# Input layer-norm statistics computed two tiles ahead, with one square root, reciprocal and bias step per pair of node tiles

A Trainium2 kernel in raw Bass, reviewed for correctness before it was run.

## The reference

~~~python
import numpy as np
import jax
import jax.numpy as jnp
def _softmax(x, axis=-1):
    return jax.nn.softmax(x, axis=axis)
def _gelu(x):
    return jax.nn.gelu(x, approximate=True)
def _silu(x):
    return jax.nn.silu(x)
def _sigmoid(x):
    return jax.nn.sigmoid(x)
def _layernorm(x, axis=-1, eps=1e-05):
    m = jnp.mean(x, axis=axis, keepdims=True)
    v = jnp.var(x, axis=axis, keepdims=True)
    return (x - m) / jnp.sqrt(v + eps)
def _scatter_add(tgt, idx, src, axis=0):
    return tgt.at[idx].add(src)
def _segment_sum(src, seg, n):
    return jax.ops.segment_sum(src, seg, n)
kernel_name = 'mk_gnn_ffn_d1_gnn_r16_8a17b1'
def setup_inputs(seed: int=0):
    np.random.seed(seed)
    _w = jnp.asarray
    def _rec_inputs():
        import jax
        import jax.numpy as jnp
        _gk = jax.random.key(seed)
        x = -0.0003713 + 1 * jax.random.normal(jax.random.fold_in(_gk, 1), (6250, 256), jnp.float32)
        src = jax.random.randint(jax.random.fold_in(_gk, 2), (100000,), 0, 6250, jnp.int32)
        dst = jax.random.randint(jax.random.fold_in(_gk, 3), (100000,), 0, 6250, jnp.int32)
        _o = jnp.argsort(dst, stable=True)
        src = src[_o]
        dst = dst[_o]
        return (x, src, dst)
    x, src, dst = _rec_inputs()
    def _L0_gnn_setup():
        import jax, jax.numpy as jnp
        import numpy as np
        N_NODES = 3125
        N_EDGES = 20000
        IN_DIM = 256
        HID = 256
        N_LAYERS = 4
        EPS = 1e-05
        key = jax.random.key(seed)
        ks = jax.random.split(key, 12)
        s = 0.05
        x = jax.random.normal(ks[0], (N_NODES, IN_DIM), jnp.float32)
        rows = jax.random.randint(ks[1], (N_EDGES,), 0, N_NODES, dtype=jnp.int32)
        cols = jax.random.randint(ks[2], (N_EDGES,), 0, N_NODES, dtype=jnp.int32)
        W_in = jax.random.normal(ks[3], (IN_DIM, HID), jnp.float32) * s
        b_in = jnp.zeros((HID,), jnp.float32)
        Wl = jax.random.normal(ks[4], (N_LAYERS, HID, HID), jnp.float32) * s
        bl = jnp.zeros((N_LAYERS, HID), jnp.float32)
        Wg = jax.random.normal(ks[5], (N_LAYERS, HID, HID), jnp.float32) * s
        bg = jnp.zeros((N_LAYERS, HID), jnp.float32)
        gamma = jnp.ones((N_LAYERS, HID), jnp.float32)
        beta = jnp.zeros((N_LAYERS, HID), jnp.float32)
        return {'x': x, 'rows': rows, 'cols': cols, 'W_in': W_in, 'b_in': b_in, 'Wl': Wl, 'bl': bl, 'Wg': Wg, 'bg': bg, 'gamma': gamma, 'beta': beta}
    _L0_gnn_all = _L0_gnn_setup()
    _L0_gnn_in = {k: v for k, v in _L0_gnn_all.items() if k in ('W_in', 'b_in', 'Wl', 'bl', 'Wg', 'bg', 'gamma', 'beta')}
    del _L0_gnn_all
    def _L0_ffn_setup():
        import math
        import jax, jax.numpy as jnp
        import numpy as np
        CAPACITY_FACTOR = 1.25
        TOP_K = 2
        LN_EPS = 1e-05
        def _layer_norm(x, gamma, beta):
            mu = jnp.mean(x, axis=-1, keepdims=True)
            var = jnp.var(x, axis=-1, keepdims=True)
            return (x - mu) * jax.lax.rsqrt(var + LN_EPS) * gamma + beta
        key = jax.random.key(seed)
        ks = jax.random.split(key, 4)
        B, S, D, F, E = (8, 256, 256, 512, 8)
        x = jax.random.normal(ks[0], (B, S, D), dtype=jnp.float32)
        Wr = jax.random.normal(ks[1], (D, E), dtype=jnp.float32) / np.sqrt(D)
        br = jnp.zeros((E,), jnp.float32)
        W1 = jax.random.normal(ks[2], (E, D, F), dtype=jnp.float32) / np.sqrt(D)
        b1 = jnp.zeros((E, F), jnp.float32)
        W2 = jax.random.normal(ks[3], (E, F, D), dtype=jnp.float32) / np.sqrt(F)
        b2 = jnp.zeros((E, D), jnp.float32)
        gamma = jnp.ones((D,), jnp.float32)
        beta = jnp.zeros((D,), jnp.float32)
        return {'x': x, 'Wr': Wr, 'br': br, 'W1': W1, 'b1': b1, 'W2': W2, 'b2': b2, 'gamma': gamma, 'beta': beta}
    _L0_ffn_all = _L0_ffn_setup()
    _L0_ffn_in = {k: v for k, v in _L0_ffn_all.items() if k in ('Wr', 'br', 'W1', 'b1', 'W2', 'b2', 'gamma', 'beta')}
    del _L0_ffn_all
    return {'x': x, 'src': src, 'dst': dst, 'L0_gnn_W_in': _L0_gnn_in['W_in'], 'L0_gnn_b_in': _L0_gnn_in['b_in'], 'L0_gnn_Wl': _L0_gnn_in['Wl'], 'L0_gnn_bl': _L0_gnn_in['bl'], 'L0_gnn_Wg': _L0_gnn_in['Wg'], 'L0_gnn_bg': _L0_gnn_in['bg'], 'L0_gnn_gamma': _L0_gnn_in['gamma'], 'L0_gnn_beta': _L0_gnn_in['beta'], 'L0_ffn_Wr': _L0_ffn_in['Wr'], 'L0_ffn_br': _L0_ffn_in['br'], 'L0_ffn_W1': _L0_ffn_in['W1'], 'L0_ffn_b1': _L0_ffn_in['b1'], 'L0_ffn_W2': _L0_ffn_in['W2'], 'L0_ffn_b2': _L0_ffn_in['b2'], 'L0_ffn_gamma': _L0_ffn_in['gamma'], 'L0_ffn_beta': _L0_ffn_in['beta']}
def reference(x, src, dst, L0_gnn_W_in, L0_gnn_b_in, L0_gnn_Wl, L0_gnn_bl, L0_gnn_Wg, L0_gnn_bg, L0_gnn_gamma, L0_gnn_beta, L0_ffn_Wr, L0_ffn_br, L0_ffn_W1, L0_ffn_b1, L0_ffn_W2, L0_ffn_b2, L0_ffn_gamma, L0_ffn_beta):
    import jax
    import jax.numpy as jnp
    def _L0_gnn_ref(x, rows, cols, W_in, b_in, Wl, bl, Wg, bg, gamma, beta):
        import jax, jax.numpy as jnp
        import numpy as np
        N_NODES = 3125
        N_EDGES = 20000
        IN_DIM = 256
        HID = 256
        N_LAYERS = 4
        EPS = 1e-05
        n = x.shape[0]
        deg = jax.ops.segment_sum(jnp.ones(rows.shape, x.dtype), rows, num_segments=n) + 1.0
        dinv = jax.lax.rsqrt(deg)[:, None]
        h = x @ W_in + b_in
        for l in range(Wl.shape[0]):
            h_scaled = h * dinv
            msg = jax.ops.segment_sum(h_scaled[cols], rows, num_segments=n) * dinv
            global_ctx = jnp.mean(h, axis=0) @ Wg[l] + bg[l]
            z = jax.nn.relu((h + msg) @ Wl[l] + bl[l] + global_ctx)
            mu = jnp.mean(z, axis=-1, keepdims=True)
            var = jnp.var(z, axis=-1, keepdims=True)
            h = (z - mu) * jax.lax.rsqrt(var + EPS) * gamma[l] + beta[l]
        return h
    def _L0_ffn_ref(x, Wr, br, W1, b1, W2, b2, gamma, beta):
        import math
        import jax, jax.numpy as jnp
        import numpy as np
        CAPACITY_FACTOR = 1.25
        TOP_K = 2
        LN_EPS = 1e-05
        def _layer_norm(x, gamma, beta):
            mu = jnp.mean(x, axis=-1, keepdims=True)
            var = jnp.var(x, axis=-1, keepdims=True)
            return (x - mu) * jax.lax.rsqrt(var + LN_EPS) * gamma + beta
        B, S, D = x.shape
        E = Wr.shape[1]
        N = B * S
        K = TOP_K
        logits = jnp.mean(x, axis=1) @ Wr + br
        routing_weights = jax.nn.softmax(logits, axis=-1)
        capacity = float(math.ceil(N * CAPACITY_FACTOR / E))
        expected_loads = routing_weights.sum(axis=0) * (N / B)
        scale = jnp.where(expected_loads > capacity, capacity / expected_loads, 1.0)
        routing_weights = jax.nn.softmax(routing_weights * scale, axis=-1)
        rw_tok = jnp.broadcast_to(routing_weights[:, None, :], (B, S, E)).reshape(N, E)
        top_w, top_i = jax.lax.top_k(rw_tok, K)
        top_w = jax.nn.softmax(top_w, axis=-1)
        xf = x.reshape(N, D)
        h = jax.nn.gelu(jnp.einsum('nd,edf->enf', xf, W1) + b1[:, None, :], approximate=False)
        y = jnp.einsum('enf,efd->end', h, W2) + b2[:, None, :]
        w_dense = jnp.zeros((N, E), x.dtype).at[jnp.arange(N)[:, None], top_i].add(top_w)
        out = jnp.einsum('ne,end->nd', w_dense, y).reshape(B, S, D)
        out = _layer_norm(out + x, gamma, beta)
        return out
    x = x + _L0_gnn_ref(_layernorm(x, axis=-1), src, dst, L0_gnn_W_in, L0_gnn_b_in, L0_gnn_Wl, L0_gnn_bl, L0_gnn_Wg, L0_gnn_bg, L0_gnn_gamma, L0_gnn_beta)
    x = x + _L0_ffn_ref(_layernorm(x, axis=-1)[None], L0_ffn_Wr, L0_ffn_br, L0_ffn_W1, L0_ffn_b1, L0_ffn_W2, L0_ffn_b2, L0_ffn_gamma, L0_ffn_beta)[0]
    return x
_drawn_inputs = setup_inputs
def setup_inputs(seed=0):
    import zlib
    import numpy as np
    out = dict(_drawn_inputs(seed))
    spreads = {'L0_gnn_b_in': (0.0, 0.1),
     'L0_gnn_bl': (0.0, 0.1),
     'L0_gnn_bg': (0.0, 0.1),
     'L0_gnn_gamma': (1.0, 0.2),
     'L0_gnn_beta': (0.0, 0.1),
     'L0_ffn_br': (0.0, 0.1),
     'L0_ffn_b1': (0.0, 0.436),
     'L0_ffn_b2': (0.0, 0.288),
     'L0_ffn_gamma': (1.0, 0.2),
     'L0_ffn_beta': (0.0, 0.1)}
    factors = {}
    for name, (base, spread) in spreads.items():
        noise = np.random.default_rng([zlib.crc32(name.encode()), seed]).standard_normal(out[name].shape)
        drawn = base * np.exp(spread * noise) if base else spread * noise
        out[name] = jnp.asarray(drawn.astype(out[name].dtype))
    for name, factor in factors.items():
        out[name] = (out[name] * factor).astype(out[name].dtype)
    return out
~~~

## The kernel before

This version passed the check below.

Parts that the change does not touch are left out, as marked.

~~~python
import concourse.bass as bass
from concourse import mybir
from contextlib import ExitStack
F32 = mybir.dt.float32
F16 = mybir.dt.float16
BF16 = mybir.dt.bfloat16
F8 = mybir.dt.float8e4
I32 = mybir.dt.int32
I16 = mybir.dt.int16
U32 = mybir.dt.uint32
U16 = mybir.dt.uint16
U8 = mybir.dt.uint8
ALU = mybir.AluOpType
ACT = mybir.ActivationFunctionType
AX = mybir.AxisListType.X
ds = bass.ds
P = 128
N = 6250
NE = 100000
D = 256
KC = D // P
T = -(-N // P)
LAST = N - (T - 1) * P
NB = -(-NE // P)
CH = -(-NB // P)
WIN = 18
STEP_LO, STEP_HI = 13, 17
SLOTS = STEP_HI + WIN
PAIRS = T // 2
COLS = -(-NB // WIN) * WIN
PK = 5
LANES = 11
PARTS = -(-P // LANES)
WP = -(-T * LANES // 4) * 4
HALFP = WP // 2
FIELDS = -(-T // PK)
W = PK * P
HALF = W // 2
MG = 4
MLOOP = (T - 1) // (2 * MG)
XT = 2 * MG
PLANES = 3
RING = 3
LOOP = (T - 1) // RING
LAYERS = 4
SEVEN = 7
XS = 4
assert T % SEVEN == 0
EX, FF, TOP = 8, 512, 2
FC = FF // P
PADDST = (T + 1) * P - P // 2 + 8
EPS = 1e-5
SPAN = 30000.0
ROWNORM = 16.0
CAPACITY = float(-(-N * 5 // (4 * EX)))
DIV = -(-2048 // LANES)
CONSTS = 13
SUP = RING
GR = LOOP + 1
ZSCALE = 1024.0
TINY = 1e-15
SCAN = 512
TURN_AT, PRODUCT_AT = 0, 8
GROUP = 4
STARTS = tuple(range(0, 48, GROUP)) + (47, 48)
WIDTHS = (GROUP,) * 11 + (3, 1, 1)
GROUPS = len(STARTS)
PAIRED = (0, 1) * 6 + (2, 1)
COLUMN = (0,) * 12 + (3, 0)
LOOPED = 5
PIECES = 32
ENDING = 6
OPENING = (1, 2, 3, 4, 5, 6, 0)
FIRST = (4, 5, 1, 2, 3, 6, 0)
EARLY = [c * SEVEN + k for c in FIRST[:2] for k in range(SEVEN)]
assert FIRST[:2] == (4, 5) and 4 * SEVEN * D >= T * P
FULLEST = 2040.0
BOUND_M, MEAN_M, CONTEXT_M = 29, 31, 36
PRODUCTS_AT = {"first": {4: 48, 20: "mean", 24: "context"}, "four": {4: 0, 14: 1, 24: 2, 34: 3},
               "three": {5: 0, 17: 1, 29: 2, 41: 3}, 12: {8: 44, 34: 45}, 13: {10: 46, 36: 47}}
def hold(eng, sem, value):
    eng.wait_ge(sem, value)
    eng.nop(nofuse=True)
class Steps:
    def __init__(self, eng, sem):
        self.eng, self.sem, self.base, self.k = eng, sem, 0, 0
    def at(self, base):
        self.base, self.k = base, 0
    def done(self, ins):
        ins.then_inc(self.sem, 1)
        self.k += 1
    def wait(self):
        self.eng.wait_ge(self.sem, self.base + self.k)
    def hold(self):
        hold(self.eng, self.sem, self.base + self.k)
def build(nc, x, src, dst, W_in, b_in, Wl, bl, Wg, bg, gamma, beta, Wr, br, W1, b1, W2, b2, fgamma, fbeta, out):
    assert all(e * DIV >> 11 == e // LANES for e in range(P)) and 2 * PARTS <= 24 and 2 * PAIRS == T - 1
    assert RING * LOOP == T - 1 and 2 * MG * MLOOP == T - 1 and NB <= 2 * 512 and FIELDS <= 10
    A = nc.dram_tensor("adjacency", [T, P, T, P // 4], I32).ap()
    AG = nc.dram_tensor("adjacency_general", [FIELDS * PK, PLANES, P, T + 1, P], BF16).ap()
    ctx = ExitStack()
    with ctx:
        def sb(name, shape, dt=F32):
            return ctx.enter_context(nc.sbuf_tensor(name, shape, dt))
        def sem(name):
            return ctx.enter_context(nc.semaphore(name))
        tab = sb("tab", [P, 2 * T, 2 * D], F16)
        tabf = tab[:, :, :].rearrange("p t f -> p (t f)").bitcast(F32)
        X = tabf[:, 0:T * D].rearrange("p (t f) -> p t f", f=D)
        H = tabf[:, T * D:].rearrange("p (t f) -> p t f", f=D)
# ... lines 111 to 132 left out
        first = tabf[:, 0:T * D]
        at[0] = 0
        W1_s = scratch(TOP * KC * FF, first).rearrange("p (k f) -> p k f", f=FF)
        W2_s = scratch(TOP * FC * D, first).rearrange("p (a c f) -> p a c f", a=TOP, c=FC)
        SUPW = SUP * P
# ... lines 138 to 158 left out
        RW = 10944
        region = sb("region", [P, RW])
        at[0] = 0
        def work(*shape):
            words = 1
# ... lines 164 to 167 left out
        hot_a = work(WIN * P // 2).bitcast(F16).rearrange("p (s j) -> p s j", j=WIN)
        at[0] = 0
        ghot_s = work(WIN * W // 2).bitcast(BF16).rearrange("p (j s) -> p j s", s=W)
        ghot_d = work(WIN * P // 2).bitcast(F16).rearrange("p (s j) -> p s j", j=WIN)
        gwords = work(W).bitcast(I32)
        gmasked = work(PLANES * W).bitcast(I32).rearrange("p (k s) -> p k s", s=W)
        LW = 2 * LAYERS * KC * D + 2 * D
# ... lines 175 to 177 left out
        hsum = later[:, LW - 2 * D:LW - D]
        bias = later[:, LW - D:LW]
        at[0] = 0
        masked_w = part(later, 4 * WP, LW)
        masked8 = masked_w.bitcast(U8).rearrange("p (k s b) -> p k s b", k=4, b=4)
# ... lines 183 to 187 left out
        hot_d = [hot_a, hot_b]
        at[0] = 0
        Abuf = work(GROUP * T * P // 4)
        A_s = Abuf.bitcast(F8).rearrange("p (c d m s) -> p c d m s", c=T // SEVEN, d=GROUP, s=P)
        A32_s = Abuf.bitcast(I32).rearrange("p (c d w) -> p c d w", c=T // SEVEN, d=GROUP)
        AG_s = Abuf[:, 0:(T + 1) * P // 2].bitcast(BF16).rearrange("p (m s) -> p m s", s=P)
        after_a = at[0]
        sT = work(2 * KC * GROUP * P // 2).bitcast(F16).rearrange("p (b k n) -> p b k n", b=2, k=KC)
        diag_more = work((T - T // 2) * P // 2).bitcast(F16).rearrange("p (t s) -> p t s", s=P)
# ... lines 197 to 203 left out
        own_a8 = own_a.bitcast(F8).rearrange("p (t s) -> p t s", s=P)
        assert at[0] <= RW and bg_at + LAYERS * D <= own_at
        gT = region[:, after_a:after_a + RING * SUPW].rearrange("p (b n) -> p b n", n=SUPW)
        gx = Abuf[:, 0:2 * TOP * FC * SUPW].bitcast(F16).rearrange("p (b a f n) -> p b a f n", b=2, a=2, n=SUPW)
        Wsq = region[:, bg_at:bg_at + KC * D].rearrange("p (k f) -> p k f", k=KC)
        mean_s = sb("mean_s", [P, KC, P])
        xnb = sb("xnb", [P, D])
        xnT = sb("xnT", [P, KC, P])
        iota = sb("iota", [P, P], F16)
# ... lines 213 to 222 left out
        valid = sb("valid", [P, T])
        eps_c = sb("eps_c", [P, 1])
        half_c = sb("half_c", [P, 1])
        Win_s = sb("Win_s", [P, KC, D])
# ... lines 227 to 242 left out
        y_scale = sb("y_scale", [P, 1])
        idle_gelu = sb("idle_gelu", [1, 1])
        bad = sb("bad", [P, 1])
        flag = sb("flag", [1, 1], I32)
        degp = sb("degp", [P, T])
        root = sb("root", [P, T])
        dinv = sb("dinv", [P, T])
        gmax = sb("gmax", [P, 2 * LAYERS])
        bound = sb("bound", [P, LAYERS])
        upscale = sb("upscale", [P, LAYERS])
        c_back = sb("c_back", [P, LAYERS * T])
        c_layer = sb("c_layer", [P, LAYERS])
        c_node = sb("c_node", [P, T])
        wbound = sb("wbound", [P, LAYERS + 1])
        s_scale = sb("s_scale", [P, 1])
        s_back = sb("s_back", [P, 1])
        wscale = sb("wscale", [P, LAYERS])
        c_write = sb("c_write", [P, LAYERS * T])
        nmax = sb("nmax", [P, 2])
        nstd = sb("nstd", [P, 1])
        mv_all = sb("mv_all", [P, T, 2])
        rstd_all = sb("rstd_all", [P, T])
        st = sb("st", [P, 6])
        mv = sb("mv", [P, 2])
        mv2 = sb("mv2", [P, 2])
        drel = [sb(f"drel{b}", [P, WIN], F16) for b in range(2)]
        xst = sb("xst", [P, 6])
        xmv = sb("xmv", [P, 2])
        xsd = sb("xsd", [P, 1])
        xrs = sb("xrs", [P, 1])
        xnb_bias = sb("xnb_bias", [P, 1])
        sd = sb("sd", [P, 1])
        rs = sb("rs", [P, 1])
        sd2 = sb("sd2", [P, 1])
        Wr_s = sb("Wr_s", [P, KC, EX])
        br_s = sb("br_s", [1, EX])
        mcol = sb("mcol", [P, KC])
        ra = sb("ra", [1, 12, EX])
        rscal = sb("rscal", [1, 3, 4])
        topi = sb("topi", [1, EX], U32)
        topw = sb("topw", [P, TOP])
        b1_s = sb("b1_s", [P, TOP, FC])
        fgam = sb("fgam", [P, D])
        fbet = sb("fbet", [P, D])
        bank = [ctx.enter_context(nc.psum_tensor(f"bank{i}", [P, 512], F32)) for i in range(8)]
        T3 = [bank[i][:, 0:D].rearrange("p (k n) -> p k n", k=KC) for i in range(8)]
        sums = [[bank[0], bank[1]], [bank[2], bank[3]], [bank[6], bank[7]]]
        def diag_of(t):
            return diag_s[:, t, :] if t < T // 2 else diag_more[:, t - T // 2, :]
        raw_set = sem("raw_set")
        edges_in = sem("edges_in")
        wts_in = sem("wts_in")
        x0_in = sem("x0_in")
        x_in = [sem(f"x_in{c}") for c in range(MLOOP)]
        const_set = sem("const_set")
        pool_step = sem("pool_step")
        dve_setup = sem("dve_setup")
        raw_cast = sem("raw_cast")
# ... lines 301 to 328 left out
        dve_x = sem("dve_x")
        xvar_ready = sem("xvar_ready")
        xstd_ready = sem("xstd_ready")
        xscale_ready = sem("xscale_ready")
        xn_ready = sem("xn_ready")
        xnT_done = sem("xnT_done")
        xnT_copied = sem("xnT_copied")
# ... lines 336 to 394 left out
        sel_ready = sem("sel_ready")
        g_scale_set = sem("g_scale_set")
        w1_in = [sem(f"w1_in{a}") for a in range(TOP)]
        b2_in = sem("b2_in")
        w2_in = sem("w2_in")
        w1_high = sem("w1_high")
        w1_split = sem("w1_split")
        w2_high = sem("w2_high")
        w2_split = sem("w2_split")
        ew_ready = sem("ew_ready")
        xf_ready = sem("xf_ready")
        xfT_done = sem("xfT_done")
        xfT_copied = sem("xfT_copied")
        xfT_split = sem("xfT_split")
        g_high = sem("g_high")
        g_split = sem("g_split")
        up_done = sem("up_done")
        gelu_done = sem("gelu_done")
        down_done = sem("down_done")
        y_taken = sem("y_taken")
        dve_ffn = sem("dve_ffn")
        fvar_ready = sem("fvar_ready")
        pool_ffn = sem("pool_ffn")
        frstd_ready = sem("frstd_ready")
        out_ready = sem("out_ready")
        out_out = [sem(f"out_out{u}") for u in range(RING)]
        block = ctx.enter_context(nc.Block())
        CX = 2
        CT = 6
        CE = 4
        CF = 8
        OUT_PER = [16 * (LOOP + 1), 16 * LOOP, 16 * LOOP]
        def spans(f):
            return f * PK, min(PK, T - f * PK)
        def looped_groups(eng, step, l, i0, i1):
            with eng.Fori(i0, i1) as i:
                for h in range(2):
                    step(l * GROUPS + (2 * i + h), l * T + (2 * GROUP * i + GROUP * h), 2 * i + h,
                         2 * GROUP * i + GROUP * h, h, GROUP, 0)
        def chunk_order(g, begin=OPENING):
            order = list(begin)
            for k in range(1, g + 1):
                mine = sorted(set((STARTS[k] + d) // SEVEN for d in range(WIDTHS[k])))
                order = [c for c in order if c not in mine] + mine
            return order
        def one_group(step, l, g):
            step(l * GROUPS + g, l * T + STARTS[g], g, STARTS[g], PAIRED[g], WIDTHS[g], COLUMN[g])
        def rows(t):
            return P if t < T - 1 else LAST
        def in_group(i):
            return min(SUP, T - i * SUP) if 0 <= i < GR else 0
        def tiles3(eng, step):
            with eng.Fori(0, LOOP) as i:
                for u in range(RING):
                    step(i * RING + u, i, u, P)
            step(T - 1, LOOP, 0, LAST)
        def columns_all(step):
            step(0, 0, 0)
            for i in range(MLOOP):
                for k in range(1, 2 * MG + 1):
                    step(i * (2 * MG) + k, k, i)
# ... lines 456 to 468 left out
        def _(sp):
# ... lines 470 to 484 left out
            sp.wait_ge(raw_set, 2)
            sp.dma_start(X[:, 0, :], x[0:P, :]).then_inc(x0_in, 16)
            sp.dma_start(Win_s[:], W_in.rearrange("(k p) f -> p k f", p=P)).then_inc(wts_in, 16)
            sp.dma_start(bin_s[:], b_in.rearrange("(o f) -> o f", o=1).to_broadcast([P, D])).then_inc(wts_in, 16)
            for c in range(MLOOP):
                t, n = 1 + c * XT, XT if c < MLOOP - 1 else XT - 1
                sp.dma_start(X[:, t:t + n, :], x[t * P:(t + n) * P, :].rearrange("(t p) f -> p t f", p=P)).then_inc(x_in[c], 16)
            sp.dma_start(X[0:LAST, T - 1, :], x[(T - 1) * P:N, :]).then_inc(x_in[MLOOP - 1], 16)
            for s, v in ((gam, gamma), (bet, beta), (blg, bl)):
                sp.dma_start(s[:], v.rearrange("(o l) f -> o l f", o=1).to_broadcast([P, LAYERS, D])).then_inc(wts_in, 16)
# ... lines 495 to 498 left out
            def write(h, m0, slot, width):
                sp.wait_ge(staged, m0 + width + 1)
                sp.dma_start(A[:, :, ds(m0, width), :].rearrange("t p m s -> p t (m s)"),
                             stage32[h][:, :, slot:slot + width, :].rearrange("p t m s -> p t (m s)")).then_inc(a_written[h], 16)
            with sp.Fori(0, MLOOP - 1) as i:
                for h in range(2):
                    write(h, i * (2 * MG) + h * MG, 0, MG)
# ... lines 506 to 508 left out
            def load(gi, g, t0, w, c):
                sp.dma_start(A32_s[:, c, 0:w, :],
                             A[ds(t0, w), :, c * SEVEN:(c + 1) * SEVEN, :].rearrange("d p m s -> p d (m s)")
                             ).then_inc(a_in[c], 16)
            sp.wait_ge(a_written[0], 16 * (MLOOP + 1))
            sp.wait_ge(a_written[1], 16 * MLOOP)
            sp.wait_ge(hot_used, T * WIN)
            for c in FIRST[:2]:
# ... lines 517 to 522 left out
            def fast():
                def load_group(l, g, begin):
                    for c in chunk_order(g - 1 if g else GROUPS - 1, begin):
                        sp.wait_ge(a_used[c], l * GROUPS + g)
                        load(l * GROUPS + g, g, STARTS[g], WIDTHS[g], c)
                sp.sem_inc(weights_asked, 1)
                sp.wait_ge(a_written[1], 16 * (MLOOP + 2))
                load(0, 0, 0, GROUP, FIRST[2])
                sp.wait_ge(a_written[0], 16 * (MLOOP + 2))
                load(0, 0, 0, GROUP, FIRST[3])
                own_blocks()
# ... lines 534 to 540 left out
            def general():
                sp.wait_ge(a_written[0], 16 * (MLOOP + 2))
                sp.wait_ge(a_written[1], 16 * (MLOOP + 2))
                def planes(n, m, g):
                    sp.wait_ge(g_staged, n + 2)
# ... lines 546 to 589 left out
        def _(pool):
# ... lines 591 to 626 left out
            def again(t, u, r):
                hold(pool, x1_ready, t + 1)
                nc.gpsimd.dma_start(xb[0:r, u, :], x[ds(t * P, r), :]).then_inc(x2_in[u], 16)
            with pool.Fori(0, T // XS) as i:
# ... lines 631 to 633 left out
            def rsqrt(t):
                r = rows(t)
                hold(pool, fvar_ready, t + 1)
                nc.gpsimd.tensor_scalar(sd[0:r, :], mv[0:r, 1:2], EPS, 1.0, ALU.add, ALU.mult).then_inc(pool_ffn, 1)
                hold(pool, pool_ffn, t + 1)
                nc.gpsimd.tensor_tensor(rs[0:r, :], sd[0:r, :], half_c[0:r, :], ALU.pow).then_inc(frstd_ready, 1)
            for t in range(T):
                rsqrt(t)
        @block.vector
        def _(dve):
# ... lines 644 to 649 left out
            dve.sem_inc(out_ready, SUP)
            own.done(v.memset(eps_c[:], EPS))
            own.done(v.memset(before[:], 0.0))
            dve.wait_ge(edges_in, 96)
# ... lines 654 to 691 left out
            own.done(v.scalar_tensor_tensor(out=src_w, in0=part_int[:], scalar=float(LANES - P), in1=srcf[:],
                                            op0=ALU.mult, op1=ALU.add))
            own.wait()
            own.done(v.tensor_scalar(lane[:], field[:], 11, None, ALU.logical_shift_right))
            own.wait()
            own.done(v.scalar_tensor_tensor(out=src_col, in0=lane[:], scalar=float(-LANES), in1=src_w,
                                            op0=ALU.mult, op1=ALU.add))
            own.done(v.tensor_scalar(field[:], lane[:], 2, 127, ALU.mult, ALU.add))
            own.wait()
            own.done(v.tensor_scalar(src_w.bitcast(I32), field[:], 23, None, ALU.logical_shift_left))
            own.wait()
            own.done(v.tensor_scalar(mean_last[:], mean_w[:], valid[:, T - 1:T], None, ALU.mult))
            own.wait()
            x_own = Steps(dve, dve_x)
            def freed(m, slot):
                q = m // 2 - 1
                return 2 * q * WIN + (slot + 1 if slot < STEP_LO else WIN + min(slot - STEP_LO, WIN - 1) + 1)
            def relative(m):
                start = dve.value_load(starts[0:1, m:m + 1], min_val=0, max_val=COLS - WIN)
                v.tensor_scalar(drel[m % 2][:], dstf[:, ds(start, WIN)], tile_base[:, m:m + 1], None,
                                ALU.subtract).then_inc(drel_ready, 1)
            def hot_rows(m):
                if m > 1:
                    dve.wait_ge(hot_used, (m - 1) * WIN)
                dve.wait_ge(drel_ready, m + 1)
                v.tensor_tensor(hot_d[m % 2], rep[:], drel[m % 2][:].unsqueeze(1).to_broadcast([P, P, WIN]),
                                ALU.is_equal).then_inc(hot_d_ready, 1)
            first_block = [None]
            def hots(m, k, i):
                x_own.at(m * CX)
                if m % 2 == 0:
                    first_block[0] = dve.value_load(starts[0:1, m:m + 1], min_val=0,
                                                    max_val=COLS - (SLOTS if m < T - 1 else WIN))
                if m == 0:
                    relative(0)
                slots = range(WIN) if m % 2 == 0 else range(WIN, SLOTS)
                for at, j in enumerate(slots):
                    if m > 1:
                        dve.wait_ge(hot_used, freed(m, j))
                    v.tensor_scalar(hot_s[:, j, :], iota_w[:, 0:WP], src_col[:, ds(first_block[0] + j, 1)],
                                    src_w[:, ds(first_block[0] + j, 1)], ALU.is_equal, ALU.mult).then_inc(hot_ready, 1)
                    if m == 0 and at == 0:
                        hot_rows(0)
                    if at == 1:
                        dve.wait_ge(x_in[i] if k else x0_in, 32 if k and i == MLOOP - 1 else 16)
                        x_own.done(v.bn_stats(xst[:], X[:, m, :]))
                    if at == 2:
                        x_own.hold()
                        v.bn_aggr(xmv[:], xst[:]).then_inc(xvar_ready, 1)
                    if k and at == 6:
                        mask(m - 1, (k - 1) % 2)
                    if m < T - 1 and at == 9:
                        relative(m + 1)
                    if at == 10:
                        dve.wait_ge(xstd_ready, m + 1)
                        if k:
                            dve.wait_ge(xn_ready, m)
                        x_own.done(v.reciprocal(xrs[:], xsd[:]))
                    if at == 11:
                        x_own.wait()
                        v.tensor_scalar(xnb_bias[:], xmv[:, 0:1], xrs[:], -1.0, ALU.mult, ALU.mult).then_inc(xscale_ready, 1)
                    if m < T - 1 and at == 12:
                        hot_rows(m + 1)
                assert x_own.k == CX
            def mask(m, a):
                dve.wait_ge(words_ready, m + 2)
                dve.wait_ge(staged, m + 1)
                for s in range(4):
                    v.tensor_scalar(masked16[:, s, :], words16[:, a, :], 2 * s, 0x0303, ALU.logical_shift_right,
                                    ALU.bitwise_and).then_inc(masks_ready, 1)
            columns_all(hots)
            dve.wait_ge(wts_in, WTS)
            dve.wait_ge(hot_used, (T - 1) * WIN)
            v.tensor_tensor(Wsq, Win_s[:], Win_s[:], ALU.mult).then_inc(wsq_set, 1)
            own.done(v.tensor_reduce(gmax[:], layer_rows[:, LAYERS:3 * LAYERS, :], AX, ALU.max, apply_absolute_value=True))
            own.done(v.tensor_reduce(nmax[:, 1:2], bin_s[:], AX, ALU.max, apply_absolute_value=True))
            mask(T - 1, (T - 1) % 2)
            dve.wait_ge(a_written[0], 16 * (MLOOP + 1))
            dve.wait_ge(deg_done, T)
            for f in range(PARTS - ENDING, PARTS):
                n = min(LANES, P - f * LANES)
                dve.wait_ge(masks_ready, 4 * (T - 1) + f % 4 + 1)
                counts = masked8[:, f % 4, 0:T * LANES, f // 4].rearrange("p (t s) -> p t s", s=LANES)
                v.tensor_copy(stage[0][:, :, 0, f * LANES:f * LANES + n], counts[:, :, 0:n], saturate=False).then_inc(last_staged, 1)
            dve.wait_ge(masks_ready, 4 * T)
            own.wait()
            own.done(v.scalar_tensor_tensor(out=bound[:, 1:LAYERS], in0=gmax[:, 0:LAYERS - 1], scalar=ROWNORM,
                                            in1=gmax[:, LAYERS:2 * LAYERS - 1], op0=ALU.mult, op1=ALU.add))
            dve.wait_ge(norms_done, 1)
            v.reduce_max(nmax[:, 0:1], bank[2][:, 0:D], AX).then_inc(sqrt_asked, 1)
            dve.wait_ge(sqrt_done, 1)
# ... lines 783 to 786 left out
            own.wait()
            own.done(v.reciprocal(upscale[:], bound[:]))
            own.wait()
            def scales(steps, k):
                v.tensor_scalar(degp[:], bank[6][:, 0:T], 1.0, None, ALU.add).then_inc(sqrt_asked, 1)
                dve.wait_ge(sqrt_done, k)
                steps.done(v.reciprocal(dinv[:], root[:]))
                steps.wait()
                steps.done(v.tensor_scalar(c_write[:, 0:T], dinv[:], upscale[:, 0:1], None, ALU.mult))
# ... lines 796 to 805 left out
            v.tensor_scalar(flag[:], bank[4][0:1, 0:1], float(NE), None, ALU.not_equal).then_inc(flag_set, 1)
            def low(n, to, h, at, made):
                dve.wait_ge(made, n + 1)
                v.scalar_tensor_tensor(out=tab[:, to, D:2 * D], in0=h, scalar=c_write[:, ds(at, 1)],
                                       in1=tab[:, to, 0:D], op0=ALU.mult, op1=ALU.subtract).then_inc(tab_ready, 1)
            def add_rows(t, h):
# ... lines 812 to 890 left out
            own.wait()
            v.reciprocal(wscale[:], wbound[:, 0:LAYERS]).then_inc(wscale_set, 1)
            dve.wait_ge(s_rooted, 2)
            own.done(v.tensor_scalar(s_back[:], s_back[:], 2.02, None, ALU.mult))
# ... lines 895 to 935 left out
            def one(l, n0, last):
# ... lines 937 to 950 left out
                def norm(n, t, g, d, between=None):
# ... lines 952 to 963 left out
                    tile_own.hold()
                    v.bn_aggr(mv[:], st[:]).then_inc(var_ready, 1)
                    if between:
                        between()
# ... lines 968 to 1105 left out
            def g_low(i, f):
                q, w = i * TOP * FC + f, in_group(i) * P if in_group(i) == SUP else LAST
                dve.wait_ge(g_high, q + 1)
                v.scalar_tensor_tensor(out=gx[:, i % 2, 1, f, 0:w], in0=gT[:, q % RING, 0:w],
                                       scalar=g_scale[:, f // FC:f // FC + 1], in1=gx[:, i % 2, 0, f, 0:w], op0=ALU.mult,
                                       op1=ALU.subtract).then_inc(g_split, 1)
            def gathered(t):
                u, r = t % SUP, rows(t)
                dve.wait_ge(down_done, t + 1)
                v.scalar_tensor_tensor(out=Zg[0:r], in0=bank[5 + u][0:r, 0:D], scalar=y_scale[0:r, :],
                                       in1=xf_s[0:r, t % (4 * SUP), :], op0=ALU.mult, op1=ALU.add).then_inc(y_taken, 1)
                hold(dve, y_taken, t + 1)
                own.done(v.bn_stats(st[0:r, :], Zg[0:r]))
                own.hold()
                v.bn_aggr(mv[0:r, :], st[0:r, :]).then_inc(fvar_ready, 1)
            def result(t):
                i, u, r = t // SUP, t % SUP, rows(t)
# ... lines 1123 to 1142 left out
            own.wait()
            own.done(v.reciprocal(e_most[:, 0:1], e_most[:, 1:2]))
            own.wait()
            v.scalar_tensor_tensor(out=g_scale[:], in0=topw[:], scalar=e_most[:, 0:1], in1=e_sel[:, :, 4], op0=ALU.mult,
# ... lines 1147 to 1217 left out
            for i in range(GR + 1):
                ffn(i)
        @block.scalar
        def _(act):
            a = nc.scalar
            act.sem_inc(scan_done, 2)
            for s in (staged, words_ready, g_words, g_staged):
                act.sem_inc(s, 1)
            def unpack(m, k, i, between=None, parts=PARTS):
                h, slot = k // MG % 2, k % MG
                if slot == 0:
                    act.wait_ge(a_written[h], 16 * (i + k // (2 * MG) + 1))
                    act.wait_ge(deg_done, m + 1)
                for f in sorted(range(parts), key=lambda f: f % 4):
                    n = min(LANES, P - f * LANES)
                    if f < 4:
                        hold(act, masks_ready, m * 4 + f + 1)
                    counts = masked8[:, f % 4, 0:T * LANES, f // 4].rearrange("p (t s) -> p t s", s=LANES)
                    ins = a.activation(stage[h][:, :, slot, f * LANES:f * LANES + n], counts[:, :, 0:n], ACT.Copy,
                                       saturate=False)
                    if between and f == 1:
                        between()
                ins.then_inc(staged, 1)
            def h0(t):
                hold(act, in_mm, t + 1)
                a.activation(X[:, t, :], bank[7][:, 0:D], ACT.Copy).then_inc(h0_ready, 1)
            def extract(m, k, i):
                act.wait_ge(xvar_ready, m + 1)
                a.activation(xsd[:], xmv[:, 1:2], ACT.Sqrt, bias=eps_c[:]).then_inc(xstd_ready, 1)
                if k:
                    act.wait_ge(xnT_done, m)
                    a.activation(xnT[:], T3[4], ACT.Copy).then_inc(xnT_copied, 1)
                    unpack(m - 1, k - 1, i)
                hold(act, xscale_ready, m + 1)
                a.activation(xnb[:], X[:, m, :], ACT.Identity, scale=xrs[:], bias=xnb_bias[:]).then_inc(xn_ready, 1)
                if k:
                    h0(m - 1)
                act.wait_ge(hot_used, (m + 1) * WIN)
                for half in range(2):
                    ins = a.activation(words[:, k % 2, half * HALFP:(half + 1) * HALFP],
                                       bank[k % 2 * 2 + half][:, 0:HALFP], ACT.Copy)
                ins.then_inc(words_ready, 1)
            columns_all(extract)
            def last_rows():
                act.wait_ge(xnT_done, T)
                a.activation(xnT[:], T3[4], ACT.Copy).then_inc(xnT_copied, 1)
            unpack(T - 1, 2 * MG, MLOOP - 1, last_rows, PARTS - ENDING)
            h0(T - 1)
            act.wait_ge(sqrt_asked, 1)
            a.activation(nstd[:], nmax[:, 0:1], ACT.Sqrt).then_inc(sqrt_done, 1)
            def general():
                act.wait_ge(a_written[0], 16 * (MLOOP + 2))
                act.wait_ge(a_written[1], 16 * (MLOOP + 2))
                def word(n, m, g):
                    act.wait_ge(g_used, (n + 1) * COLS + WIN)
                    act.wait_ge(g_masked, n + 1)
                    for half in range(2):
                        ins = a.activation(gwords[:, half * HALF:(half + 1) * HALF], bank[half][:, 0:HALF], ACT.Copy)
                    ins.then_inc(g_words, 1)
                    act.wait_ge(g_masked, n + 2)
                    act.wait_ge(g_written, (n + 1) * (16 * PLANES))
                    act.wait_ge(g_deg, n + 1)
# ... lines 1280 to 1283 left out
                act.wait_ge(sqrt_asked, 3)
                a.activation(root[:], degp[:], ACT.Sqrt).then_inc(sqrt_done, 1)
                act.wait_ge(scales_set, 2)
                for t in EARLY:
                    a.activation(tab[:, T + t, 0:D], X[:, t, :], ACT.Copy, scale=c_write[:, t:t + 1]).then_inc(high_again, 1)
            act.wait_ge(sqrt_asked, 2)
            a.activation(root[:], degp[:], ACT.Sqrt).then_inc(sqrt_done, 1)
            def high(n, to, h, at, asked, done):
                act.wait_ge(asked, n + 1)
                a.activation(tab[:, to, 0:D], h, ACT.Copy, scale=c_write[:, ds(at, 1)]).then_inc(done, 1)
            act.wait_ge(a_written[0], 16 * (MLOOP + 1))
            act.wait_ge(a_written[1], 16 * (MLOOP + 2))
            act.wait_ge(scales_set, 1)
            def first_high(t):
                a.activation(tab[:, T + t, 0:D], X[:, t, :], ACT.Copy, scale=c_write[:, ds(t, 1)]).then_inc(hi0_ready, 1)
            with act.Fori(4, 6) as i:
                for k in range(SEVEN):
                    first_high(i * SEVEN + k)
            f = read_flag(act)
            with act.If(f == 1):
                general()
            act.wait_ge(a_written[0], 16 * (MLOOP + 2))
            with act.Fori(1, 4) as i:
                for k in range(SEVEN):
# ... lines 1308 to 1311 left out
            act.wait_ge(wsum_done, 1)
            a.activation(s_back[:], bank[6][:, LAYERS:LAYERS + 1], ACT.Sqrt).then_inc(s_rooted, 1)
            act.wait_ge(s_rooted, 1)
            a.activation(s_back[:], s_back[:], ACT.Sqrt).then_inc(s_rooted, 1)
            act.wait_ge(mean_done, 1)
            a.activation(mean_s[:], T3[5], ACT.Copy).then_inc(mean_copied, 1)
            act.wait_ge(wscale_set, 1)
            for l in range(LAYERS):
                a.activation(Wx[:, 0, l, :, :], Wl_s[:, l, :, :], ACT.Copy, scale=wscale[:, l:l + 1]).then_inc(whi_done, 1)
            def mean_copy(l):
                act.wait_ge(mean_done, l + 1)
                a.activation(mean_s[:], T3[5], ACT.Copy).then_inc(mean_copied, 1)
            act.wait_ge(wx_ready, 1)
            def spread(t):
                act.wait_ge(var2_ready, t + 1)
                a.activation(sd2[:], mv_all[:, t, 1:2], ACT.Sqrt, bias=eps_c[:]).then_inc(std2_ready, 1)
            def one(l, n0, last):
                there = (l & 1) * T
# ... lines 1330 to 1332 left out
                def high_sums(gi, free, pair, w, col):
# ... lines 1334 to 1336 left out
                    for k in range(KC):
                        a.activation(sT[:, 0, k, col * P:(col + w) * P], sums[pair][k][:, 0:w * P], ACT.Copy,
                                     scale=s_scale[:]).then_inc(s_high, 1)
                def norm(n, t, between=None):
                    if last and not (isinstance(t, int) and t == 0):
                        spread(t - 1)
                    act.wait_ge(var_ready, n + 2)
                    a.activation(sd[:], mv[:, 1:2], ACT.Sqrt, bias=eps_c[:]).then_inc(std_ready, 1)
                    if between:
                        between()
# ... lines 1347 to 1383 left out
            def xf(t):
                r = rows(t)
                if t >= 4 * SUP:
                    act.wait_ge(y_taken, t - 4 * SUP + 1)
                a.activation(xf_s[0:r, t % (4 * SUP), :], H[0:r, t, :], ACT.Identity, scale=rstd_all[0:r, t:t + 1],
                             bias=off_all[0:r, t:t + 1]).then_inc(xf_ready, 1)
            def xf_high(t):
                i, u, r = t // SUP, t % SUP, rows(t)
                act.wait_ge(xfT_done, t + 1)
                a.activation(xfT[:, i % 2, 0, :, u * P:u * P + r], T3[3 + u % 2][:, :, 0:r], ACT.Copy,
                             scale=ZSCALE).then_inc(xfT_copied, 1)
            def exponent(k, row, width):
                act.wait_ge(exp_asked, k + 1)
# ... lines 1397 to 1407 left out
            def w1_high_part(e):
                act.wait_ge(sel_ready, e + 1)
                act.wait_ge(w1_in[e], 16)
                for k in range(e * KC, (e + 1) * KC):
                    a.activation(W1x[:, 0, k, :], W1_s[:, k, :], ACT.Copy, scale=e_sel[:, e, 0:1]).then_inc(w1_high, 1)
            def w2_high_part(e):
                act.wait_ge(w2_in, 16 * TOP)
                a.activation(W2x[:, 0, e, :, :], W2_s[:, e, :, :], ACT.Copy, scale=e_sel[:, e, 1:2]).then_inc(w2_high, 1)
            def gelu(i, f):
                q, e, w = i * TOP * FC + f, f // FC, in_group(i) * P if in_group(i) == SUP else LAST
# ... lines 1418 to 1420 left out
                a.activation(gT[:, q % RING, 0:w], bank[q % RING][:, 0:w], ACT.Gelu, bias=b1_s[:, e, f % FC:f % FC + 1],
                             scale=e_sel[:, e, 2:3]).then_inc(gelu_done, 1)
                if f == 0 and i > 1:
                    act.wait_ge(down_done, (i - 1) * SUP)
                act.wait_ge(g_scale_set, 1)
                act.wait_ge(gelu_done, q + 1)
                a.activation(gx[:, i % 2, 0, f, 0:w], gT[:, q % RING, 0:w], ACT.Copy,
                             scale=g_scale[:, e:e + 1]).then_inc(g_high, 1)
            AHEAD = (3, 6, 7)
            W2_AT = (3, 5)
# ... lines 1431 to 1448 left out
        def _(pe):
# ... lines 1450 to 1496 left out
            def turn(t):
                pe.wait_ge(xn_ready, t + 1)
                for k in range(KC):
                    ins = nc.tensor.transpose(T3[4][:, k, :], xnb[:, k * P:(k + 1) * P], ident[:])
# ... lines 1501 to 1697 left out
            def turn(t):
                u, r = t % SUP, rows(t)
                pe.wait_ge(xf_ready, t + 1)
                if t > 1:
                    pe.wait_ge(xfT_split, t - 2 if u == 1 else t - 1 if u == 2 else t)
                for k in range(KC):
                    ins = nc.tensor.transpose(T3[3 + u % 2][:, k, 0:r], xf_s[0:r, t % (4 * SUP), k * P:(k + 1) * P],
# ... lines 1705 to 1710 left out
            SPLIT = ((0, 0), (0, 1), (1, 0))
# ... lines 1712 to 1752 left out
WTS = 16 * (2 + 3 + 4)
_INS = ["x", "src", "dst", "L0_gnn_W_in", "L0_gnn_b_in", "L0_gnn_Wl", "L0_gnn_bl", "L0_gnn_Wg", "L0_gnn_bg",
        "L0_gnn_gamma", "L0_gnn_beta", "L0_ffn_Wr", "L0_ffn_br", "L0_ffn_W1", "L0_ffn_b1", "L0_ffn_W2", "L0_ffn_b2",
        "L0_ffn_gamma", "L0_ffn_beta"]
def kernel(**inputs):
# ... lines 1758 to 1762 left out
    for name in _INS:
        a = np.ascontiguousarray(inputs[name])
        arrays[f"in_{name}"] = a
        args.append(nc.dram_tensor(f"in_{name}", a.shape, mybir.dt.from_np(a.dtype), kind="ExternalInput").ap())
    out = nc.dram_tensor("out", [N, D], F32, kind="ExternalOutput").ap()
# ... lines 1768 to 1771 left out
~~~

## The change

The first sweep over the 49 node tiles normalises each row of x while it builds the adjacency counts. The change runs the VectorE statistics two tiles ahead. It does the ScalarE square root, the reciprocal and the bias product once per pair of tiles instead of once per tile. Moments, reciprocals and biases are kept for two pairs, so that ScalarE can normalise one pair while the next is prepared. This removes small instructions and round trips between the engines from the busy hot-row loop.

~~~diff
--- before.py
+++ after.py
@@ -266,12 +266,12 @@
         mv = sb("mv", [P, 2])
         mv2 = sb("mv2", [P, 2])
         drel = [sb(f"drel{b}", [P, WIN], F16) for b in range(2)]
         xst = sb("xst", [P, 6])
-        xmv = sb("xmv", [P, 2])
-        xsd = sb("xsd", [P, 1])
-        xrs = sb("xrs", [P, 1])
-        xnb_bias = sb("xnb_bias", [P, 1])
+        xmv = sb("xmv", [P, 2, 2, 2])
+        xsd = sb("xsd", [P, 2])
+        xrs = sb("xrs", [P, 2, 2])
+        xnb_bias = sb("xnb_bias", [P, 2, 2])
         sd = sb("sd", [P, 1])
         rs = sb("rs", [P, 1])
         sd2 = sb("sd2", [P, 1])
         Wr_s = sb("Wr_s", [P, KC, EX])
@@ -418,9 +418,8 @@
         frstd_ready = sem("frstd_ready")
         out_ready = sem("out_ready")
         out_out = [sem(f"out_out{u}") for u in range(RING)]
         block = ctx.enter_context(nc.Block())
-        CX = 2
         CT = 6
         CE = 4
         CF = 8
         OUT_PER = [16 * (LOOP + 1), 16 * LOOP, 16 * LOOP]
@@ -715,11 +714,19 @@
                     dve.wait_ge(hot_used, (m - 1) * WIN)
                 dve.wait_ge(drel_ready, m + 1)
                 v.tensor_tensor(hot_d[m % 2], rep[:], drel[m % 2][:].unsqueeze(1).to_broadcast([P, P, WIN]),
                                 ALU.is_equal).then_inc(hot_d_ready, 1)
+            def x_stats(s):
+                c = (s - 1) // XT if s < T - 1 else MLOOP - 1
+                dve.wait_ge(x_in[c] if s else x0_in, 32 if s and c == MLOOP - 1 else 16)
+                x_own.done(v.bn_stats(xst[:], X[:, s, :]))
+            def x_moments(s):
+                x_own.hold()
+                ins = v.bn_aggr(xmv[:, s // 2 % 2, s % 2, :], xst[:])
+                if s % 2 or s == T - 1:
+                    ins.then_inc(xvar_ready, 1)
             first_block = [None]
             def hots(m, k, i):
-                x_own.at(m * CX)
                 if m % 2 == 0:
                     first_block[0] = dve.value_load(starts[0:1, m:m + 1], min_val=0,
                                                     max_val=COLS - (SLOTS if m < T - 1 else WIN))
                 if m == 0:
@@ -731,29 +738,33 @@
                     v.tensor_scalar(hot_s[:, j, :], iota_w[:, 0:WP], src_col[:, ds(first_block[0] + j, 1)],
                                     src_w[:, ds(first_block[0] + j, 1)], ALU.is_equal, ALU.mult).then_inc(hot_ready, 1)
                     if m == 0 and at == 0:
                         hot_rows(0)
-                    if at == 1:
-                        dve.wait_ge(x_in[i] if k else x0_in, 32 if k and i == MLOOP - 1 else 16)
-                        x_own.done(v.bn_stats(xst[:], X[:, m, :]))
-                    if at == 2:
-                        x_own.hold()
-                        v.bn_aggr(xmv[:], xst[:]).then_inc(xvar_ready, 1)
+                    if m == 0 and at in (1, 3):
+                        x_stats(at // 2)
+                    if m == 0 and at in (2, 4):
+                        x_moments(at // 2 - 1)
+                    if at == (5 if m == 0 else 1) and m + 2 < T:
+                        x_stats(m + 2)
+                    if at == (6 if m == 0 else 2) and m + 2 < T:
+                        x_moments(m + 2)
                     if k and at == 6:
                         mask(m - 1, (k - 1) % 2)
                     if m < T - 1 and at == 9:
                         relative(m + 1)
-                    if at == 10:
-                        dve.wait_ge(xstd_ready, m + 1)
-                        if k:
-                            dve.wait_ge(xn_ready, m)
-                        x_own.done(v.reciprocal(xrs[:], xsd[:]))
-                    if at == 11:
+                    if at == 10 and (m == 0 or m % 2):
+                        q = (m + 1) // 2
+                        dve.wait_ge(xstd_ready, q + 1)
+                        if q > 1:
+                            dve.wait_ge(xn_ready, 2 * q - 2)
+                        x_own.done(v.reciprocal(xrs[:, q % 2, :], xsd[:]))
+                    if at == 11 and (m == 0 or m % 2):
+                        q = (m + 1) // 2
                         x_own.wait()
-                        v.tensor_scalar(xnb_bias[:], xmv[:, 0:1], xrs[:], -1.0, ALU.mult, ALU.mult).then_inc(xscale_ready, 1)
+                        v.scalar_tensor_tensor(out=xnb_bias[:, q % 2, :], in0=xmv[:, q % 2, :, 0], scalar=-1.0,
+                                               in1=xrs[:, q % 2, :], op0=ALU.mult, op1=ALU.mult).then_inc(xscale_ready, 1)
                     if m < T - 1 and at == 12:
                         hot_rows(m + 1)
-                assert x_own.k == CX
             def mask(m, a):
                 dve.wait_ge(words_ready, m + 2)
                 dve.wait_ge(staged, m + 1)
                 for s in range(4):
@@ -1241,16 +1252,20 @@
             def h0(t):
                 hold(act, in_mm, t + 1)
                 a.activation(X[:, t, :], bank[7][:, 0:D], ACT.Copy).then_inc(h0_ready, 1)
             def extract(m, k, i):
-                act.wait_ge(xvar_ready, m + 1)
-                a.activation(xsd[:], xmv[:, 1:2], ACT.Sqrt, bias=eps_c[:]).then_inc(xstd_ready, 1)
+                if m == 0 or m % 2:
+                    q = (m + 1) // 2
+                    act.wait_ge(xvar_ready, q + 1)
+                    a.activation(xsd[:], xmv[:, q % 2, :, 1], ACT.Sqrt, bias=eps_c[:]).then_inc(xstd_ready, 1)
                 if k:
                     act.wait_ge(xnT_done, m)
                     a.activation(xnT[:], T3[4], ACT.Copy).then_inc(xnT_copied, 1)
                     unpack(m - 1, k - 1, i)
-                hold(act, xscale_ready, m + 1)
-                a.activation(xnb[:], X[:, m, :], ACT.Identity, scale=xrs[:], bias=xnb_bias[:]).then_inc(xn_ready, 1)
+                hold(act, xscale_ready, m // 2 + 1)
+                at = m // 2 % 2, slice(m % 2, m % 2 + 1)
+                a.activation(xnb[:], X[:, m, :], ACT.Identity, scale=xrs[:, at[0], at[1]],
+                             bias=xnb_bias[:, at[0], at[1]]).then_inc(xn_ready, 1)
                 if k:
                     h0(m - 1)
                 act.wait_ge(hot_used, (m + 1) * WIN)
                 for half in range(2):
~~~

## The check

The check is the build for the chip, then a run in the instruction-level simulator with its race detector on. The run must end, and the outputs must be finite and agree with the reference within bounds. The ways it can end:

A. it passes
B. a data race: two accesses to the same memory (SBUF, PSUM or DRAM) that nothing orders, a PSUM bank conflict among them
C. a semaphore race: a wait that different increments can meet, or an increment or clear that is not ordered with a wait and can change what the wait sees
D. deadlock or hang: instructions wait on each other for ever, whether the build finds the cycle, the simulator stops, or the run times out
E. NaN or inf turns up in an output or on the way
F. wrong values: finite, but they differ from the reference by more than the check allows
G. a read of memory that was never written or still holds another tile's data, or an access out of bounds
H. the build refuses the kernel: no space, an operand or instruction that the hardware rules do not allow, or a check of the builder such as low-precision accumulation
I. the chip stops the program with an error

## The review, before the run

T is 49, so pairs q = 0..23 hold tiles 2q and 2q+1, and pair 24 holds tile 48 alone.

**Semaphore counts**
- `xvar_ready` rises on odd s and on s = 48, 25 times in all. ScalarE waits for `q + 1` at m = 0 and at every odd m, which is 1..25.
- `xstd_ready` and `xscale_ready` each rise 25 times. `hold(act, xscale_ready, m // 2 + 1)` runs from 1 to 25.
- `xn_ready` still rises once per tile, so the PE wait in `turn` keeps its meaning.
- `x_own` loses its per-tile base and counts straight on: 49 statistics plus 25 reciprocals. Each wait covers everything issued so far.

**Deadlock**
- At odd m, `x_moments(m + 2)` at slot 2 completes pair (m+1)/2 (except pair 24, which `x_moments(48)` has already completed at m = 46). ScalarE takes its root at the head of `extract(m)`, and VectorE waits for it at slot 10.
- `mask(m - 1, ...)` at slot 6 already needs the end of `extract(m - 1)`, so slot 10 adds no cycle.
- Scales for tile m > 0 are issued by tile m-1 at the latest. At m = 0, tiles 0 and 1 have their moments by slot 4, before slot 10.
- The x DMAs are not gated on this loop, so the earlier `x_in` waits are safe. For s = 1..48 the chunk index is 0..5, and chunk 5 waits for 32. Tile 0 uses `x0_in`.

**Buffers**
- `xmv`: the even `bn_aggr` has no increment. The odd one follows it on the same in-order engine and carries it, as the last `ins.then_inc(words_ready, 1)` does for two copies. Reuse comes two pairs later, after `xstd_ready` and after `words_ready`, whose `extract` held on `xscale_ready`.
- `xsd` is single. ScalarE rewrites it only after `xvar_ready` q+1. That increment comes from an instruction after pair q-1's reciprocal, which `x_own.wait()` has seen finish.
- `xrs` and `xnb_bias`: `xn_ready >= 2 * q - 2` means tiles up to 2q-3 are normalised, exactly the last readers of that half.
- `X`: `h0(t)` overwrites tile t only after normalisation, transpose and matmul, so its statistics are long finished.
- Pair 24 reads `xmv[:, 0, 1, :]`, left by tile 45. It is written and finite, and its result is never used.

**Least trusted: `xst`, still one buffer**
- Each `bn_aggr` waits for its `bn_stats` through `x_own.hold()`, so the read after write is closed.
- The reverse hazard is the next `bn_stats` overwriting what the previous `bn_aggr` reads.
- For even m >= 2, `hot_rows(m + 1)` waits on `drel_ready` from `relative(m + 1)`, issued after that `bn_aggr`. For odd m, the `xstd_ready` wait closes it.
- `bn_aggr(2)` is covered by `x_own.wait()` after the first reciprocal.
- At m = 0, `bn_aggr(0)` at slot 2 and `bn_stats(1)` at slot 3 have only program order and one hot-row instruction between them. The same holds for `bn_aggr(1)` and `bn_stats(2)`.
- This is a write after read in one in-order engine. The Trainium skill's page "VectorE: DVE Perf Modes" reports stale data for a same-engine read after write, not for this direction. A detector that demands a semaphore for every same-engine conflict would report it here.

**Shapes and numerics**
- The root, reciprocal and bias product all work on [P, 2] operands. The slice in `at` gives ScalarE [P, 1] pointers.
- The local `at` in `extract` shadows the allocator list only inside that function.
- `scalar_tensor_tensor` forms (-1 · mean) · rstd, the same value as before up to sign placement.
- The four tensors grow by 13 words (52 bytes) per partition. PSUM is untouched.

A 0.76, B 0.15, C 0.02, D 0.02, E 0.005, F 0.015, G 0.01, H 0.015, I 0.005

Forecast: A.

## The result

The version failed with a data race.

~~~text
RaceCondition: Single-core race (core 0)
WRITE(xst) without proper synchronization with prior op READ(xst) which is DVE instruction #41, but this WRITE is only synchronized with DVE instructions through #39.
Prior Instruction I-1284 : DVE BNStatsAggregate out=[dt.float32@xmv_set:[[8, 128], [1, 2]]] in=[dt.float32@xst_set:[[6, 128], [1, 6]]] 
Current Instruction I-1299 : DVE BNStats wait:S[x_in0]>=16 out=[dt.float32@xst_set:[[6, 128], [1, 6]]] in=[dt.float32@tab_set+256:[[25088, 128], [1, 256]]]  update:S[dve_x]++1
~~~

## The repair

A later version passed the same check. Against the failing version:

~~~diff
--- before.py
+++ after.py
@@ -261,22 +261,22 @@
         nmax = sb("nmax", [P, 2])
         nstd = sb("nstd", [P, 1])
         mv_all = sb("mv_all", [P, T, 2])
         rstd_all = sb("rstd_all", [P, T])
         st = sb("st", [P, 6])
         mv = sb("mv", [P, 2])
         mv2 = sb("mv2", [P, 2])
         drel = [sb(f"drel{b}", [P, WIN], F16) for b in range(2)]
         xst = sb("xst", [P, 6])
-        xmv = sb("xmv", [P, 2, 2, 2])
-        xsd = sb("xsd", [P, 2])
-        xrs = sb("xrs", [P, 2, 2])
-        xnb_bias = sb("xnb_bias", [P, 2, 2])
+        xmv = mv_all[:, 0:4, :].rearrange("p (q a) m -> p q a m", a=2)
+        xsd = rstd_all[:, 0:2]
+        xrs = rstd_all[:, 2:6].rearrange("p (q a) -> p q a", a=2)
+        xnb_bias = rstd_all[:, 6:10].rearrange("p (q a) -> p q a", a=2)
         sd = sb("sd", [P, 1])
         rs = sb("rs", [P, 1])
         sd2 = sb("sd2", [P, 1])
         Wr_s = sb("Wr_s", [P, KC, EX])
         br_s = sb("br_s", [1, EX])
         mcol = sb("mcol", [P, KC])
         ra = sb("ra", [1, 12, EX])
         rscal = sb("rscal", [1, 3, 4])
         topi = sb("topi", [1, EX], U32)
@@ -712,24 +712,24 @@
             def hot_rows(m):
                 if m > 1:
                     dve.wait_ge(hot_used, (m - 1) * WIN)
                 dve.wait_ge(drel_ready, m + 1)
                 v.tensor_tensor(hot_d[m % 2], rep[:], drel[m % 2][:].unsqueeze(1).to_broadcast([P, P, WIN]),
                                 ALU.is_equal).then_inc(hot_d_ready, 1)
             def x_stats(s):
                 c = (s - 1) // XT if s < T - 1 else MLOOP - 1
                 dve.wait_ge(x_in[c] if s else x0_in, 32 if s and c == MLOOP - 1 else 16)
+                if s:
+                    dve.wait_ge(xvar_ready, s)
                 x_own.done(v.bn_stats(xst[:], X[:, s, :]))
             def x_moments(s):
                 x_own.hold()
-                ins = v.bn_aggr(xmv[:, s // 2 % 2, s % 2, :], xst[:])
-                if s % 2 or s == T - 1:
-                    ins.then_inc(xvar_ready, 1)
+                v.bn_aggr(xmv[:, s // 2 % 2, s % 2, :], xst[:]).then_inc(xvar_ready, 1)
             first_block = [None]
             def hots(m, k, i):
                 if m % 2 == 0:
                     first_block[0] = dve.value_load(starts[0:1, m:m + 1], min_val=0,
                                                     max_val=COLS - (SLOTS if m < T - 1 else WIN))
                 if m == 0:
                     relative(0)
                 slots = range(WIN) if m % 2 == 0 else range(WIN, SLOTS)
                 for at, j in enumerate(slots):
@@ -750,19 +750,19 @@
                     if k and at == 6:
                         mask(m - 1, (k - 1) % 2)
                     if m < T - 1 and at == 9:
                         relative(m + 1)
                     if at == 10 and (m == 0 or m % 2):
                         q = (m + 1) // 2
                         dve.wait_ge(xstd_ready, q + 1)
                         if q > 1:
                             dve.wait_ge(xn_ready, 2 * q - 2)
-                        x_own.done(v.reciprocal(xrs[:, q % 2, :], xsd[:]))
+                        x_own.done(v.reciprocal(xrs[:, q % 2, :], xsd))
                     if at == 11 and (m == 0 or m % 2):
                         q = (m + 1) // 2
                         x_own.wait()
                         v.scalar_tensor_tensor(out=xnb_bias[:, q % 2, :], in0=xmv[:, q % 2, :, 0], scalar=-1.0,
                                                in1=xrs[:, q % 2, :], op0=ALU.mult, op1=ALU.mult).then_inc(xscale_ready, 1)
                     if m < T - 1 and at == 12:
                         hot_rows(m + 1)
             def mask(m, a):
                 dve.wait_ge(words_ready, m + 2)
@@ -1249,20 +1249,20 @@
                     if between and f == 1:
                         between()
                 ins.then_inc(staged, 1)
             def h0(t):
                 hold(act, in_mm, t + 1)
                 a.activation(X[:, t, :], bank[7][:, 0:D], ACT.Copy).then_inc(h0_ready, 1)
             def extract(m, k, i):
                 if m == 0 or m % 2:
                     q = (m + 1) // 2
-                    act.wait_ge(xvar_ready, q + 1)
-                    a.activation(xsd[:], xmv[:, q % 2, :, 1], ACT.Sqrt, bias=eps_c[:]).then_inc(xstd_ready, 1)
+                    act.wait_ge(xvar_ready, min(2 * q + 2, T))
+                    a.activation(xsd, xmv[:, q % 2, :, 1], ACT.Sqrt, bias=eps_c[:]).then_inc(xstd_ready, 1)
                 if k:
                     act.wait_ge(xnT_done, m)
                     a.activation(xnT[:], T3[4], ACT.Copy).then_inc(xnT_copied, 1)
                     unpack(m - 1, k - 1, i)
                 hold(act, xscale_ready, m // 2 + 1)
                 at = m // 2 % 2, slice(m % 2, m % 2 + 1)
                 a.activation(xnb[:], X[:, m, :], ACT.Identity, scale=xrs[:, at[0], at[1]],
                              bias=xnb_bias[:, at[0], at[1]]).then_inc(xn_ready, 1)
                 if k:
~~~

## Which parts matter

Each of these was run through the same check:

- the repair without its part at lines 759 to 759 (from `x_own.done(v.reciprocal(xrs[:, q % 2, :], xsd[:]))`) of the failing version: passed the check
- only the part of the repair at lines 721 to 721 (from `x_own.done(v.bn_stats(xst[:], X[:, s, :]))`) of the failing version: deadlocked ("DeadlockException: Deadlock detected! / simulate(): machine quiescent with 42 timeline(s) still parked — deadlock: /   core 0 I-1300: parked on SemWait { wait: SyncWait { sync_type: semaphore, id: 144, ant_name: Some("xvar_ready"), wait_mode: sem_ge_imm, wait_value: Some(1), wait_reg: None }, receive_overhead_ns: 7 }")
- only the part of the repair at lines 724 to 726 (from `ins = v.bn_aggr(xmv[:, s // 2 % 2, s % 2, :], xst[:])`) of the failing version: read memory that it had not written, or went out of bounds ("RuntimeError: Attempt to read data for sbuf tensor xmv (id: 76) accessed memory that's partially uninitialized")
- the repair without its part at lines 724 to 726 (from `ins = v.bn_aggr(xmv[:, s // 2 % 2, s % 2, :], xst[:])`) of the failing version: deadlocked ("DeadlockException: Deadlock detected! / simulate(): machine quiescent with 42 timeline(s) still parked — deadlock: /   core 0 I-1300: parked on SemWait { wait: SyncWait { sync_type: semaphore, id: 144, ant_name: Some("xvar_ready"), wait_mode: sem_ge_imm, wait_value: Some(1), wait_reg: None }, receive_overhead_ns: 7 }")
- the repair without its part at lines 1258 to 1259 (from `act.wait_ge(xvar_ready, q + 1)`) of the failing version: read memory that it had not written, or went out of bounds ("RuntimeError: Attempt to read data for sbuf tensor mv_all (id: 68) accessed memory that's partially uninitialized")
- only the part of the repair at lines 270 to 273 (from `xmv = sb("xmv", [P, 2, 2, 2])`) of the failing version: failed with a data race, as before

## Why

**The fault.** `xst` is one buffer shared by every tile's statistics. `x_stats(s)` writes it with `bn_stats`, and `x_moments(s)` reads it with `bn_aggr`. `x_own.hold()` in `x_moments` orders that read after its write. Neither function orders the next write after that read.

At m = 0 the new code packs three tiles into one trip: statistics at `at` 1, 3 and 5, moments at 2, 4 and 6. The order on VectorE is `bn_stats(0)`, hot row, hold, `bn_aggr(0)`, hot row, `bn_stats(1)`. The only wait between `bn_aggr(0)` and `bn_stats(1)` is for `x_in[0]`, which says nothing about `bn_aggr(0)`. No wait could have covered that read directly, because `if s % 2 or s == T - 1:` gives the aggregate of tile 0 no increment.

**The message.**
- The reader writes `xmv` at offset 0, which is tile 0.
- The writer reads `tab_set+256`, which is `X[:, 1, :]` since D is 256. Its wait on `x_in0` also fits s = 1.
- The last wait VectorE made on its own work was the hold on `dve_x`, which proves `bn_stats(0)` complete. If the hold's nop is not counted, `bn_stats(0)` is #39, the hot row at `at` 2 is #40 and `bn_aggr(0)` is #41. That matches "only synchronized with DVE instructions through #39".

The old code had one aggregate per trip. The `xstd_ready` wait at slot 10, a round trip through ScalarE, came before the next tile's `bn_stats`. The change removed that cover at m = 0. By the same reading, `bn_aggr(1)` and `bn_stats(2)` were unordered too. The tool stopped at the first pair.

**What repairs it.** Three parts work together.
- `dve.wait_ge(xvar_ready, s)` in `x_stats` holds tile s until s aggregates have completed.
- `x_moments` now increments `xvar_ready` for every tile, 49 times, so that value s can be reached.
- ScalarE's wait becomes `min(2 * q + 2, T)`: 2 for pair 0, 48 for pair 23, 49 for the lone tile 48. It still means that the whole pair is ready.

The partial runs bear this out.
- The new wait alone deadlocks. So does the repair without the per-tile increment. In code order on VectorE, the wait of `x_stats(1)` for value 1 stands before `x_moments(1)`, which holds the first increment. The queue therefore waits for an instruction behind it. In the second of these runs ScalarE's first wait is for 2, so the parked wait for 1 must be the one in `x_stats(1)`.
- The per-tile increment alone ends in an uninitialised read of `xmv`. ScalarE's `q + 1` is met by tile 0, and the square root reads both tiles of the pair before `bn_aggr(1)` has run.
- The repair without ScalarE's new count fails in the same way on `mv_all`.

The wait is real ordering: only `bn_aggr` is shown raising that semaphore, so value s means that tiles 0 to s-1 have been read.

**What is unrelated.** Placing `xmv`, `xsd`, `xrs` and `xnb_bias` inside `mv_all` and `rstd_all` left the race as before when run alone. The repair without the `xsd[:]` edit passed.

**Not settled.** The repair without the new wait, and the three parts without the move into `mv_all`, were not run. Nor was a second `xst` buffer or a wait at m = 0 only.

## On a chip

Harm on a chip is not shown. The Trainium skill's page "VectorE: DVE Perf Modes" measures stale data for a same-engine read after write with no semaphore, and says that one intervening instruction removes it; it gives nothing for a write after a read. Here one hot-row instruction stands between `bn_aggr(0)` and `bn_stats(1)`, so damage looks unlikely, but that is inference from the page and the code.

## The review in hindsight

The review found the exact place and chose another letter. Under "Least trusted" it wrote that `bn_aggr(0)` and `bn_stats(1)` "have only program order and one hot-row instruction between them", and gave B 0.15.

The sentence "This is a write after read in one in-order engine." is true. What went wrong is the weight put on it: the forecast leaned, without support, on the race detector accepting program order on one engine for that direction, although the review itself named a detector that would not. The skill page's silence about the direction on silicon was allowed to stand in for the checker's rule.

The code could have tipped the balance. In the passing version every `bn_aggr` on `xst` was followed by the slot-10 `xstd_ready` wait before the next `bn_stats`, so that version was no evidence that the detector tolerates the bare pair. The review closed every later pair with a wait and left two at m = 0 with none. A suspicion that no line closes should have carried the forecast.

The semaphore counts and the deadlock analysis are not contradicted by the run.

## What to carry to other kernels

When work is moved ahead or a per-item round trip between engines becomes one per group, list what the removed wait also ordered, including the reuse of single scratch buffers on the same engine. Here the check reported a write after a read on VectorE that no semaphore wait ordered; program order with an instruction between did not satisfy it. Look first at the prologue, where several items run back to back without the loop's usual waits. When the semaphore's count per item changes, change the increments and every wait on it together: the partial repairs here that split them deadlocked or read unwritten memory.
